# A change to a kernel

A Trainium2 kernel in raw Bass. Each change is traced through the code before it is run; then its result is given, and at the end why.

## The inputs

From the reference program:

~~~python
kernel_name = 'mk_sandwich_d1_jaxref_r4_f94bd4'
~~~

The reference program's inputs, by name, type and shape:

~~~text
L0_attn_hidden_states: float32 [4, 1024, 256]
L0_attn_Wq: float32 [256, 256]
L0_attn_Wk: float32 [256, 256]
L0_attn_Wv: float32 [256, 256]
L0_attn_Wb: float32 [4, 256]
L0_attn_conv_q: float32 [256, 4]
L0_attn_conv_k: float32 [256, 4]
L0_attn_conv_v: float32 [256, 4]
L0_attn_fir_s: float32 [4, 64, 3]
L0_attn_fir_m: float32 [4, 64, 15]
L0_attn_fir_l: float32 [4, 64, 63]
L0_attn_gate_w: float32 [4, 5, 256]
L0_attn_gate_b: float32 [4, 5]
L0_attn_log_temp: float32 [4, 1]
L0_attn_eps_param: float32 [4, 1]
L0_attn_norm_w: float32 [64]
L0_attn_Wo: float32 [256, 256]
L0_ffn_W_r: float32 [256, 256]
L0_ffn_W_k: float32 [256, 256]
L0_ffn_W_v: float32 [256, 256]
L0_ffn_mu_r: float32 [256]
L0_ffn_mu_k: float32 [256]
~~~

## The kernel

This version passes the check below. Parts that the changes do not touch are left out, as marked.

~~~python
from contextlib import ExitStack
import concourse.bass as bass
from concourse import mybir
F32 = mybir.dt.float32
ALU = mybir.AluOpType
ACT = mybir.ActivationFunctionType
AX = mybir.AxisListType.X
P = 128
B, L, D, H = 4, 1024, 256, 4
DK = D // H
C = 64
N = L // C
HALVES = D // P
PAIRS = H // 2
U = PAIRS * B
G4 = B
BLK = B * N
TAPS = 4
PAD = TAPS - 1
LP = L + PAD
NG = 6
BAND = C // 2
ROWS = 2 * P - C
LONG, SHORT = (0, 96), (48, 96)
LEAD = 8
RING = LEAD + 1
EARLY = 6
FIRST = -14
GROUP = 4
GROUPS = N // GROUP
HALF = C // 2
QTR = C // 4
KQ = ("k0", "k1", "q0", "q1")
GC = 16
NB = 4
NF = 3
TILES = D // 4
PER = GC // 4
ROW = NF * C
FPAIRS = 2
FG = D // GC
# ... lines 42 to 44 left out
NONE = 4
NCONST = C_ONE + NONE
NSMALL = 3 * HALVES * TAPS + 2 * HALVES + 1 + PAIRS * 5 + 2 * PAIRS
def build(nc, x, out, wgate, consts, smalls, wq, wk, wv, wo, wr, wfk, wfv, fl, fms):
    ctx = ExitStack()
    with ctx:
# ... lines 51 to 54 left out
        xnT_dram = nc.dram_tensor("xnT_scratch", (P, HALVES, B, LP), F32, kind="Internal").ap()
        v_dram = nc.dram_tensor("v_scratch", (N, C, PAIRS, B, P), F32, kind="Internal").ap()
        g_dram = nc.dram_tensor("gram_scratch", (N, P, U * C), F32, kind="Internal").ap()
        y_dram = nc.dram_tensor("solved_scratch", (GROUPS, P, HALF * HALF), F32, kind="Internal").ap()
        beta_dram = nc.dram_tensor("beta_scratch", (GROUPS, P, HALF), F32, kind="Internal").ap()
# ... lines 60 to 63 left out
        ones = cst[:, C_ONE:C_ONE + NONE]
# ... lines 65 to 76 left out
        gates = sb("gates", [P, NG, PAIRS, BLK])
        gmax = sb("gmax", [P, PAIRS, BLK])
        fir = sb("fir", [P, DK, PAIRS, BLK])
        fir_flat = fir.rearrange("p d r w -> p (d r w)")
        A_V = BLK * D
        A_T = NB * NF * C * GC
        arena = sb("arena", [P, A_V + A_T])
        vwin = arena[:, 0:A_V].rearrange("p (c w) -> p c w", w=BLK)
# ... lines 85 to 96 left out
        M_TILES = L // P
        SA = 2 * M_TILES * D + HALVES * LP + HALVES * (C + L) + N * PAIRS * DK
# ... lines 99 to 101 left out
        xa2 = [carve(seq, sa, M_TILES, D), carve(fir_flat, sx, M_TILES, D)]
        xna = carve(seq, sa, M_TILES, D)
        xnT2 = [carve(seq, sa, HALVES, LP), carve(fir_flat, sx, HALVES, LP)]
        vT = carve(seq, sa, HALVES, C + L)
        vb2 = [carve(seq, sa, N // 2, PAIRS, P), carve(fir_flat, sx, N // 2, PAIRS, P)]
        gT = carve(fir_flat, sx, 2 * P)
        sf = [0]
        fprod = carve(seq, sf, 2 * FPAIRS, 2 * ROW)
        fsum = carve(seq, sf, 2 * FPAIRS, P)
# ... lines 111 to 113 left out
        xwin, cv, sq, G_tok = carve(arena, low, 2 * HALVES, B, C + PAD), carve(arena, low, 4, B, C), carve(arena, low, 2 * U, C), carve(arena, low, 2 * U, C)
# ... lines 115 to 117 left out
        ssel = carve(seq, rest_, RING, 2, U)
        beta_T, beta_blk, d2_blk = carve(seq, rest_, PAIRS, P), carve(seq, rest_, GROUPS, HALF), carve(seq, rest_, 1, HALF)
        kq, atT = [], []
        for i in range(RING):
            whole, at = (arena, low) if i < 3 else (seq, rest_) if i < EARLY else (arena, high)
            kq.append(carve(whole, at, 2 * U, C).rearrange("p (u i) t -> p u i t", i=2))
# ... lines 124 to 139 left out
        mv_a = sb("mv_a", [P, M_TILES, 2])
        ve_a = sb("ve_a", [P, M_TILES])
        rs_a = sb("rs_a", [P, M_TILES])
# ... lines 143 to 151 left out
        bank = [ctx.enter_context(nc.psum_tensor(f"bank{i}", [P, 512], F32)) for i in range(8)]
        s = {n: sem(n) for n in (
            "consts_in", "wv_in", "small_in", "wgate_in", "weights_in", "half_set", "pads_set",
            "xa_even_first_in", "xa_even_last_in", "xa_odd_first_in", "xa_odd_last_in", "a_stats", "a_rs", "a_normed", "a_xT", "a_xT_out", "xT_even_stored", "xT_odd_stored", "a_proj",
# ... lines 156 to 158 left out
            "toep_zero", *(f"toep{i}_in" for i in range(NB)), "fir_mm", "fir_prod", "fir_add", "fir_sum", "fir_turn", "fir_out", "fgate_mm", "fgate",
            "beta_mm", "beta_T", "beta_out", "beta_in",
            "state_zero", "banks_ready", "window_even_in", "window_odd_in", "v_in", "x_in", *(f"{k}_{x}" for k in ("proj", "tap", "conv", "silu", "square") for x in KQ),
            "sumsq_k", "sumsq_q", "ssel", "norms", "vp", "ov", "ktr", "ktok", "gram_0", "gram_1", "at_0", "at_1",
# ... lines 163 to 172 left out
        N_W = 6
        def rows_in_sem(b, h):
            return s[("xa_odd_" if b % 2 else "xa_even_") + ("last_in" if h else "first_in")]
        def grp(g):
            return slice(G4 * g, G4 * g + G4)
        def slot_of(n):
            return n % RING
        def group_first(n):
            g, last = divmod(n + LEAD, GROUP)
            return g if last == GROUP - 1 and g < GROUPS and n + LEAD >= 0 else None
        def solving(n):
# ... lines 184 to 192 stand in the diff
            return ap.rearrange("p (u k) -> p u k", k=k)
        @block.sync
        def _(sp):
            xam = [x[b].rearrange("(m p) c -> p m c", p=P) for b in range(B)]
            def rows_of(b, h):
                if b >= 2:
                    sp.wait_ge(s["a_normed"], 8 * (b - 2) + 4 * h + 4)
                sp.dma_start(xa2[b % 2][:, 4 * h:4 * h + 4], xam[b][:, 4 * h:4 * h + 4]).then_inc(rows_in_sem(b, h), 16)
            rows_of(0, 0)
            sp.dma_start(cst[:, :], consts).then_inc(s["consts_in"], 16)
            rows_of(0, 1)
# ... lines 204 to 208 left out
            for key, src in (("q", wq), ("k", wk), ("o", wo), ("r", wr), ("fk", wfk), ("fv", wfv)):
                sp.dma_start(w[key][:, :, :], src.rearrange("(h p) d -> p h d", p=P)).then_inc(s["weights_in"], 16)
# ... lines 211 to 238 left out
            def window_in(m):
                if m >= N:
                    return
                if m >= 2:
                    for x in KQ:
                        sp.wait_ge(s["proj_" + x], m - 1)
                for hf in range(HALVES):
                    sp.dma_start(xwin4[:, m % 2, hf], xnT_dram[:, hf, :, C * m:C * m + C + PAD]).then_inc(
                        s["window_odd_in" if m % 2 else "window_even_in"], 16)
            def values_in(n):
                if n == 0:
                    sp.wait_ge(s["fir_mm"], TILES)
# ... lines 251 to 254 left out
            def rows_in(n):
                if n == 0:
                    sp.wait_ge(s["fir_mm"], TILES)
# ... lines 258 to 312 left out
            for pr in range(PAIRS):
                for q in range(4):
                    hh, half = divmod(q, 2)
                    dst = bass.AP(beta_dram.tensor, beta_dram.offset + HALF * (16 * half + 8 * hh + G4 * pr),
                                  [[HALF, B], [HALF * P // GROUP, N], [1, HALF]])
                    sp.dma_start(dst, beta_T[0:BLK, pr, HALF * q:HALF * q + HALF]).then_inc(s["beta_out"], 16)
# ... lines 319 to 326 left out
            sp.wait_ge(s["fir_mm"], TILES // 2)
# ... lines 328 to 331 left out
            def chunk_step(n):
                m = n + LEAD
                if FIRST <= n < FIRST + 4:
                    toep_late(n)
                if -1 <= n and n + 2 <= N:
                    values_in(n + 1)
                if 0 <= m < N:
# ... lines 339 to 342 left out
                if 0 <= n + 2 < N and n + 2 >= 0:
# ... lines 344 to 348 left out
                if -1 <= n and n + 1 < N:
                    rows_in(n + 1)
            for n in range(FIRST, N + 1):
                chunk_step(n)
            sp.wait_ge(s["stored"], 64 * N)
        @block.gpsimd
        def _(pool):
            pool.memset(neg_half[:, :], -0.5).then_inc(s["half_set"], 1)
            pool.memset(powers[:, 0], 0.5).then_inc(s["half_set"], 1)
            pool.memset(powers[:, 1], -0.5).then_inc(s["half_set"], 1)
            for i in range(2):
                pool.memset(xnT2[i][:, :, 0:PAD], 0.0).then_inc(s["pads_set"], 1)
            pool.memset(vT[:, :, 0:C], 0.0).then_inc(s["pads_set"], 1)
            half8 = neg_half[:, 0:U].rearrange("p (a u) -> p a u", a=1)
            pool.wait_ge(s["half_set"], 3)
# ... lines 364 to 372 stand in the diff
                pair = slice(2 * (h % FPAIRS), 2 * (h % FPAIRS) + 2)
                parts = fprod[:, pair, :].rearrange("p q (f w) -> p q f w", f=NF)
                pool.wait_ge(s["fir_prod"], 2 * h + 2)
                if h >= FPAIRS:
                    pool.wait_ge(s["fir_turn"], 2 * (h - FPAIRS) + 2)
                pool.tensor_tensor(fsum[:, pair, :], parts[:, :, 1], parts[:, :, 2], ALU.add).then_inc(s["fir_add"], 1)
                pool.wait_ge(s["fir_add"], h + 1)
                pool.tensor_tensor(fsum[:, pair, :], fsum[:, pair, :], parts[:, :, 0], ALU.add).then_inc(s["fir_sum"], 1)
            for h in range(HALF_PAIRS):
                fir_sum(h)
            def fir_sums(n, i):
                fir_sum(late_pair(n, i))
            def scan_zero(n):
                pool.wait_ge(s["fir_mm"], TILES)
# ... lines 387 to 393 left out
            def row_gate(g, n):
                return gates[:, g, :, :].rearrange("p r (b n) -> p (r b) n", n=N)[:, :, bass.ds(n, 1)]
            def norms(n):
                pool.wait_ge(s["ssel"], n + 1)
                pool.wait_ge(s["norms"], 2 * n)
                pool.wait_ge(s["vp"], n)
                pool.tensor_tensor(rk, ssel[:, slot_of(n)], powers[:, :, :], ALU.pow).then_inc(s["norms"], 1)
                pool.wait_ge(s["norms"], 2 * n + 1)
                pool.wait_ge(s["o1"], n)
                pool.tensor_tensor(qs.rearrange("p a (u o) -> p (a u) o", o=1), row_gate(3, n),
                                   rk[:, 1].rearrange("p (u o) -> p u o", o=1), ALU.mult).then_inc(s["norms"], 1)
            def direct(n):
                pool.wait_ge(s["v_in"], 32 * n + 32)
                local = fir[:, :, :, :].rearrange("p d r (b n) -> p (r b) d n", n=N)[:, :, :, n:n + 1]
                pool.wait_ge(s["o2"], n)
                if n == 0:
                    pool.wait_ge(s["fir_out"], TILES // 4)
                pool.tensor_tensor(ov, v_c, row_gate(4, n).broadcast_to((P, U, DK)), ALU.mult).then_inc(s["ov"], 1)
# ... lines 412 to 423 left out
            def solve_column(g, j):
# ... lines 425 to 434 left out
                pool.tensor_tensor(part, below, above, ALU.mult).then_inc(s["solve"], 1)
# ... lines 436 to 463 left out
            def chunk_step(n):
# ... lines 465 to 469 left out
                now, before, ahead = 0 <= n < N, 0 <= n - 1, 0 <= n + 1 < N
# ... lines 471 to 488 left out
            for n in range(FIRST, N + 1):
                chunk_step(n)
        @block.scalar
        def _(act):
# ... lines 493 to 495 left out
            def a_xT_out(b, q):
                act.wait_ge(s["a_xT"], b * 4 + q + 1)
# ... lines 498 to 501 left out
                act.activation(xnT2[b % 2][:, :, PAD + 256 * q:PAD + 256 * q + 256],
                               bank[q % 2][:, :].rearrange("p (h t) -> p h t", h=HALVES), ACT.Copy).then_inc(s["a_xT_out"], 1)
            def a_tap(b, i):
                act.wait_ge(s["a_proj"], b * 8 + i + 1)
                act.wait_ge(s["a_vT"], b * 8 + (i - 1 if i >= 2 else 0))
                act.activation(cva[:, i % 2, :], bank[2 + i % 2][:, PAD:PAD + 256], ACT.Copy,
                               scale=conv_w[:, 2, i % 2, PAD:PAD + 1]).then_inc(s["a_tap"], 1)
# ... lines 509 to 514 left out
            def a_win_out(b, i):
                act.wait_ge(s["a_win"], b * 8 + i + 1)
                act.activation(vwin[:, P * (i % 2):P * (i % 2) + P, bass.ds(b * N + 4 * (i // 2), 4)],
                               bank[4 + i % 2][:, :].rearrange("p (k c) -> p c k", k=4), ACT.Copy).then_inc(s["a_win_out"], 1)
            def a_vb(b, i):
# ... lines 520 to 523 left out
                act.activation(vb2[b % 2][:, 2 * q:2 * q + 2, pr, :],
                               bank[4 + pr][:, :].rearrange("p (n two c) -> p n two c", two=2, c=P)[:, :, 1, :], ACT.Copy).then_inc(s["a_vb"], 1)
            def a_gT_out(b):
                act.wait_ge(s["a_gate"], b + 1)
                act.wait_ge(s["a_gturn"], b)
                act.activation(gT, bank[6][:, 0:2 * P], ACT.Copy).then_inc(s["a_gT"], 1)
# ... lines 530 to 579 left out
            act.wait_ge(s["a_win"], 8 * B)
            act.wait_ge(s["a_gturn"], B)
            for par in ("even", "odd"):
                act.wait_ge(s[f"xT_{par}_stored"], 16 * 2)
                act.wait_ge(s[f"vb_{par}_stored"], 64 * 2)
            for pr in range(PAIRS):
                act.wait_ge(s["fgate_mm"], pr + 1)
                act.activation(fgate[:, pr, :], bank[6 + pr][:, 0:2 * ROW], ACT.Copy).then_inc(s["fgate"], 1)
            act.wait_ge(s["beta_mm"], 1)
            for pr in range(PAIRS):
                act.activation(beta_T[0:BLK, pr, :], bank[6 + pr][0:BLK, 2 * ROW:2 * ROW + P], ACT.Copy).then_inc(s["beta_T"], 1)
# ... lines 591 to 597 stand in the diff
                fir_block(HALF_PAIRS // 2 - 1 + n - FIRST)
# ... lines 599 to 605 stand in the diff
                act.wait_ge(s["conv_" + KQ[t]], 3 * m + 3)
                if m >= EARLY and m < RING:
                    act.wait_ge(s["fir_mm"], TILES)
                if m >= RING:
                    act.wait_ge(s["omm"], m - RING + 1)
                act.activation(kq[slot_of(m)][:, grp(g), kind, :], cv[:, t], ACT.Silu).then_inc(s["silu_" + KQ[t]], 1)
            def square(m, t):
                kind, g = t // 2, t % 2
                act.wait_ge(s["silu_" + KQ[t]], m + 1)
                act.wait_ge(s["sumsq_" + "kq"[kind]], m)
                act.activation(sq[:, U * kind + G4 * g:U * kind + G4 * g + G4, :], kq[slot_of(m)][:, grp(g), kind, :],
                               ACT.Square).then_inc(s["square_" + KQ[t]], 1)
            def gram_out(m, g):
# ... lines 619 to 622 left out
                act.activation(G_tok4[:, m % 2, grp(g), :], units(bank[2][:, :], P)[:, :, 0:C], ACT.Copy).then_inc(s[f"g_tok_{g}"], 1)
            def ktok_out(n):
                act.wait_ge(s["ktr"], n + 1)
                act.wait_ge(s["state"], n)
                act.activation(k_tok, units(bank[0][:, :]), ACT.Copy).then_inc(s["ktok"], 1)
            def low_out(n):
# ... lines 629 to 632 left out
                act.activation(Q_low[:, :, 0:QTR], bank[3][:, 0:U * QTR].rearrange("p (u k) -> p u k", k=QTR), ACT.Copy).then_inc(s["q_low"], 1)
            def off_out(n):
                act.wait_ge(s["off_a"], n + 1)
                act.wait_ge(s["off_b"], n)
                act.activation(Q_off, bank[3][:, 0:U * HALF].rearrange("p (u k) -> p u k", k=HALF), ACT.Copy).then_inc(s["q_off"], 1)
            def u_out(n):
                act.wait_ge(s["umm"], n * 1 + 1)
                act.activation(ut, units(bank[4][:, :]), ACT.Copy).then_inc(s["ut"], 1)
            def state_out(n):
                act.wait_ge(s["state"], n * 1 + 1)
                act.wait_ge(s["omm"], n * 1 + 1)
                act.activation(S, units(bank[7][:, :]), ACT.Copy).then_inc(s["S"], 1)
# ... lines 645 to 647 left out
            def oT_out(n):
                act.wait_ge(s["oT_mm"], n * 1 + 1)
                act.activation(oT, units(bank[4][:, :]), ACT.Copy, scale=norm_w[:, 0:1]).then_inc(s["oT"], 1)
            def xf_out(n):
                act.wait_ge(s["xT"], n * 1 + 1)
                act.wait_ge(s["halo"], n * 1 + 1)
                for hf in range(HALVES):
                    act.activation(xf[:, hf, :, 1:], bank[4][:, 256 * hf:256 * hf + 256].rearrange("p (b t) -> p b t", b=B),
                                   ACT.Copy).then_inc(s["xf"], 1)
            def values(n):
# ... lines 658 to 660 left out
                for u in range(U):
                    last = act.activation(vp[:, u, :], v_c[:, u, :], ACT.Copy, scale=rk[:, 0, u:u + 1])
# ... lines 663 to 675 left out
            def chunk_step(n):
                if FIRST <= n <= FIRST + 8:
                    fir_blocks(n)
                m = n + LEAD
                lead, now, before, ahead = 0 <= m < N, 0 <= n < N, 0 <= n - 1, 0 <= n + 1 < N
# ... lines 681 to 722 left out
            for n in range(FIRST, N + 1):
                chunk_step(n)
        @block.vector
        def _(dve):
            def a_row_stats(b, h):
                tiles = range(4 * h, 4 * h + 4)
                done = 6 * b + 3 * h
                dve.wait_ge(rows_in_sem(b, h), 16 * (b // 2) + 16)
                if b:
                    dve.wait_ge(s["a_normed"], 8 * (b - 1) + 4 * h + 4)
                for m in tiles:
                    last = nc.vector.bn_stats(stats_a[:, m, :], xa2[b % 2][:, m, :])
                last.then_inc(s["a_stats"], 1)
                dve.wait_ge(s["a_stats"], done + 1)
                for m in tiles:
                    last = nc.vector.bn_aggr(mv_a[:, m, :], stats_a[:, m, :])
                last.then_inc(s["a_stats"], 1)
# ... lines 740 to 752 stand in the diff
                        if j == 0:
                            dve.wait_ge(s["small_in"], 16)
                            dve.wait_ge(s["a_tap"], b * 8 + 2 * q + i + 1)
                        else:
                            dve.wait_ge(s["a_conv"], b * 24 + 6 * q + 2 * (j - 1) + i + 1)
                        nc.vector.scalar_tensor_tensor(cva[:, i, :], bank[2 + i][:, j:j + 256],
                                                       conv_w[:, 2, i, j:j + 1], cva[:, i, :],
                                                       ALU.mult, ALU.add).then_inc(s["a_conv"], 1)
            def a_gates(b):
                dve.wait_ge(s["a_gturn"], b + 1)
                dst = gates.rearrange("p g r (b j k two) -> p b g r j k two", b=B, two=2, k=2)
# ... lines 764 to 772 left out
            def sequence(b):
                if 0 <= b < B:
                    a_conv(b, 0)
                    a_conv(b, 1)
                if 0 <= b + 1 < B:
                    a_row_stats(b + 1, 0)
                if 0 <= b < B:
                    a_conv(b, 2)
                if 0 <= b + 1 < B:
                    a_row_stats(b + 1, 1)
                if 0 <= b < B:
# ... lines 784 to 794 stand in the diff
                ins.then_inc(s["g_step"], 1)
                dve.wait_ge(s["g_step"], steps[0])
            mixing = gates[:, 0:5]
            mx4 = gmax[:, :, :].rearrange("p r (w o) -> p o r w", o=1).broadcast_to((P, 5, PAIRS, BLK))
            def gates_shifted():
                dve.wait_ge(s["a_gate_out"], 8 * B)
                dve.wait_ge(s["g_exp"], 1)
                then(nc.vector.tensor_scalar(mix_eps[:, :], mix_eps[:, :], 0.0, 0.2, ALU.max, ALU.min))
                then(nc.vector.tensor_scalar(mix_scale[:, :], mix_eps[:, :], -5.0, 1.0, ALU.mult, ALU.add))
                for g in range(5):
                    for pr in range(PAIRS):
                        last = nc.vector.tensor_scalar(gates[:, g, pr, :], gates[:, g, pr, :], gb[:, pr, g:g + 1],
                                                       inv_temp[:, pr:pr + 1], ALU.add, ALU.mult)
                then(last)
                then(nc.vector.tensor_reduce(gmax[:, :, :], mixing.rearrange("p g r w -> p r w g"), AX, ALU.max))
                then(nc.vector.tensor_tensor(mixing, mixing, mx4, ALU.subtract))
# ... lines 811 to 817 left out
            for pr in range(PAIRS):
                last = nc.vector.tensor_scalar(gmax[:, pr, :], gmax[:, pr, :], mix_scale[:, pr:pr + 1], None, ALU.mult)
            then(last)
            then(nc.vector.tensor_tensor(mixing, mixing, mx4, ALU.mult))
# ... lines 822 to 824 left out
            then(nc.vector.tensor_scalar(gates[:, 5], gates[:, 5], 0.5, 0.5, ALU.mult, ALU.add))
# ... lines 826 to 833 left out
            def fir_product(q):
                dve.wait_ge(s["fir_mm"], q + 1)
                if q >= 2 * FPAIRS:
                    dve.wait_ge(s["fir_sum"], (q - 2 * FPAIRS) // 2 + 1)
                nc.vector.tensor_tensor(fprod[:, q % (2 * FPAIRS), :], bank[fir_bank(q)][:, 0:2 * ROW], fgate[:, q // (TILES // 2), :],
                                        ALU.mult).then_inc(s["fir_prod"], 1)
            for q in range(TILES // 2):
                fir_product(q)
            def fir_products(n, i):
                fir_product(2 * late_pair(n, i))
                fir_product(2 * late_pair(n, i) + 1)
            def over(ap, u=G4):
                return ap.rearrange("p (o k) -> p o k", o=1).broadcast_to((ap.shape[0], u, C))
            def per_row(ap, g=None):
# ... lines 848 to 854 stand in the diff
                    else:
                        dve.wait_ge(s["conv_" + KQ[t]], 3 * n + j)
                    nc.vector.scalar_tensor_tensor(cv[:, t], ps[:, :, j:j + C], conv_w[:, 1 - t // 2, t % 2, j:j + 1],
                                                   cv[:, t], ALU.mult, ALU.add).then_inc(s["conv_" + KQ[t]], 1)
            def sumsq_out(m):
                dve.wait_ge(s["sumsq_k"], m + 1)
                dve.wait_ge(s["sumsq_q"], m + 1)
                if m >= RING:
                    dve.wait_ge(s["norms"], 2 * (m - RING) + 1)
                sums = bank[1][:, 0:2 * U * NONE].rearrange("p (u w) -> p u w", w=NONE)[:, :, 0:1]
                nc.vector.tensor_scalar(ssel[:, slot_of(m)].rearrange("p a (u o) -> p (a u) o", o=1), sums, L2EPS, None,
                                        ALU.add).then_inc(s["ssel"], 1)
            def at_parts(m, g):
                dve.wait_ge(s[f"gram_{g}"], m + 1)
                if 5 <= m < RING:
                    dve.wait_ge(s["fir_mm"], TILES)
                if m >= RING:
                    dve.wait_ge(s["omm"], m - RING + 1)
                nc.vector.tensor_tensor(atT[slot_of(m)][:, grp(g)], units(bank[2][:, :], P)[:, :, C:P], over(up),
                                        ALU.mult).then_inc(s[f"at_{g}"], 1)
            def blocks_scaled(g):
                dve.wait_ge(s["beta_in"], 16)
                dve.wait_ge(s["g_blk_in"], 16 * 4 * GROUP * (g + 1))
# ... lines 878 to 882 left out
                nc.vector.tensor_tensor(d2_blk[:, 0], d2_blk[:, 0], beta_blk[:, g], ALU.mult).then_inc(s["d2"], 1)
                dve.wait_ge(s["d2"], 3 * g + 3)
                by_row = d2_blk.rearrange("p a (i o) -> p (a i) o", o=1).broadcast_to((P, HALF, QTR))
                nc.vector.scalar_tensor_tensor(G_blk, G_blk, -1.0, by_row, ALU.mult, ALU.mult).then_inc(s["g_scaled"], 1)
# ... lines 887 to 890 left out
            def low_in(n):
# ... lines 892 to 894 left out
                nc.vector.tensor_tensor(right, right, bank[3][:, 0:U * HALF].rearrange("p (v k) -> p v k", k=QTR),
                                        ALU.subtract).then_inc(s["low_in"], 1)
                dve.wait_ge(s["low_in"], 2 * n + 1)
                nc.vector.transpose(Y_tok4[:, n % 2, :, 0:HALF], W_u4[:, n % 2, :, 0:HALF]).then_inc(s["low_in"], 1)
            def off_in(n):
# ... lines 900 to 902 left out
                nc.vector.tensor_tensor(corner, corner, bank[3][:, U * HALF:2 * U * HALF].rearrange("p (u k) -> p u k", k=HALF),
                                        ALU.subtract).then_inc(s["w_u"], 1)
            def rest_in(n):
# ... lines 906 to 908 left out
                nc.vector.tensor_tensor(rest, vp, units(bank[4][:, :]), ALU.subtract).then_inc(s["rest"], 1)
            def o_scaled(n):
# ... lines 911 to 913 left out
                nc.vector.tensor_tensor(o1, units(bank[5][:, :]), per_row(qs), ALU.mult).then_inc(s["o1"], 1)
# ... lines 915 to 919 left out
            def o_meansq(n):
# ... lines 921 to 923 left out
                nc.vector.tensor_scalar(oms[:, 0], oms[:, 0], 1.0 / DK, EPS, ALU.mult, ALU.add).then_inc(s["oms"], 1)
            def o_normed(n):
                dve.wait_ge(s["ro"], n * 1 + 1)
                dve.wait_ge(s["oT_mm"], n * 1)
                nc.vector.tensor_tensor(o_n, o2, per_row(ro), ALU.mult).then_inc(s["on"], 1)
# ... lines 929 to 941 left out
            def row_norm(n, i, dst, src, name):
                for j in range(2):
                    last = nc.vector.tensor_scalar(dst[:, j, :], src[:, j, :], mv[:, i, j, 0:1], rs[:, i, j:j + 1],
                                                   ALU.subtract, ALU.mult)
# ... lines 946 to 963 left out
            def shifted(n):
# ... lines 965 to 967 left out
                for hf in range(HALVES):
                    nc.vector.tensor_tensor(dx[:, hf].rearrange("p (b t) -> p b t", b=B), xf[:, hf, :, 1:],
                                            xf[:, hf, :, 0:C], ALU.subtract).then_inc(s["dx"], 1)
            def mix(n, i, dst):
# ... lines 972 to 974 left out
                for hf in range(HALVES):
                    nc.vector.scalar_tensor_tensor(dst[:, hf].rearrange("p (b t) -> p b t", b=B),
                                                   dx[:, hf].rearrange("p (b t) -> p b t", b=B), mu[:, i, hf:hf + 1],
                                                   xf[:, hf, :, 0:C], ALU.mult, ALU.add).then_inc(s[("mix_r", "mix_k")[i]], 1)
            def ffn_out(n):
# ... lines 980 to 982 left out
                nc.vector.scalar_tensor_tensor(f2, th, 1.0, bank[6][:, :].rearrange("p (j c) -> p j c", j=2),
                                               ALU.add, ALU.mult).then_inc(s["f2"], 1)
# ... lines 985 to 991 left out
            def chunk_step(n):
# ... lines 993 to 995 left out
                m = n + LEAD
                lead, now, before, ahead = 0 <= m < N, 0 <= n < N, 0 <= n - 1, 0 <= n + 1 < N
# ... lines 998 to 1041 left out
            for n in range(FIRST, N + 1):
                chunk_step(n)
        @block.tensor
        def _(pe):
            mm = nc.tensor.matmul
            pe.wait_ge(s["consts_in"], 16)
            def a_xT(b, q):
                pe.wait_ge(s["a_normed"], b * 8 + 2 * q + 2)
                if 4 * b + q >= 2:
                    pe.wait_ge(s["a_xT_out"], b * 4 + q - 1)
                for hf in range(HALVES):
                    for k in range(2):
                        last = nc.tensor.transpose(bank[q % 2][:, 256 * hf + P * k:256 * hf + P * k + P],
                                                   xna[:, 2 * q + k, P * hf:P * hf + P], ident)
                last.then_inc(s["a_xT"], 1)
            def a_proj(b, q):
                pe.wait_ge(s["wv_in"], 16)
                pe.wait_ge(s["a_xT_out"], b * 4 + q + 1)
                for oh in range(2):
                    if b or q:
                        pe.wait_ge(s["a_conv"], b * 24 + 6 * (q - 1) + 5 + oh)
                    for kh in range(HALVES):
                        last = mm(bank[2 + oh][:, 0:PAD + 256], w["v"][:, kh, P * oh:P * oh + P],
                                  xnT2[b % 2][:, kh, 256 * q:256 * q + 256 + PAD], start=(kh == 0), stop=(kh == 1))
# ... lines 1066 to 1076 left out
            def a_gate(b):
# ... lines 1078 to 1081 left out
                for kh in range(HALVES):
                    for j in range(4):
                        last = mm(bank[6][32 * j:32 * j + 32, 0:2 * P], w_gate[:, kh, :],
                                  xnT2[b % 2][:, kh, PAD + 256 * j:PAD + 256 * j + 256], start=(kh == 0), stop=(kh == 1))
# ... lines 1086 to 1091 left out
            def sequence(b):
                if 0 <= b < B:
                    a_xT(b, 0)
                    a_xT(b, 1)
                    a_proj(b, 0)
                    a_xT(b, 2)
# ... lines 1098 to 1100 left out
                    a_xT(b, 3)
# ... lines 1102 to 1107 left out
                    a_win(b, 4)
                    a_win(b, 5)
                    a_win(b, 6)
                    a_win(b, 7)
            for b in range(B):
                sequence(b)
            pe.wait_ge(s["a_win_out"], 8 * B)
            pe.wait_ge(s["a_gate_out"], 8 * B)
            pe.wait_ge(s["a_conv"], 24 * B)
            pe.wait_ge(s["a_vb"], 8 * B)
            def fir_tile(q):
# ... lines 1119 to 1128 stand in the diff
                out_ = bank[fir_bank(q)][:, 0:2 * ROW].rearrange("p (f k s t) -> p k s f t", f=NF, k=2, s=2)
                for hh in range(2):
                    for i in range(2):
                        d = 2 * dp + i
                        cin = (GC // 2) * hh + d % (GC // 2)
                        last = mm(out_[HH[i], hh], vwin[:, P * pr + 64 * hh + d, :],
                                  toep[:, g % NB, :, :, cin, :], start=True, stop=True)
# ... lines 1136 to 1144 stand in the diff
                for f in range(NF):
                    for i in range(2):
                        last = mm(bank[6 + pr][HH[i], P * f:P * f + P], gates[:, 2 - f, pr, :], ident, start=True, stop=True)
                last.then_inc(s["fgate_mm"], 1)
            def beta_turn():
                for pr in range(PAIRS):
                    pe.wait_ge(s["fgate"], pr + 1)
                    last = mm(bank[6 + pr][0:BLK, 2 * ROW:2 * ROW + P], gates[:, 5, pr, :], ident, start=True, stop=True)
                last.then_inc(s["beta_mm"], 1)
            for h in range(HALF_PAIRS):
                if h == 1:
# ... lines 1156 to 1160 left out
                fir_tile(2 * h + 1)
                if h >= 2:
                    fir_turn(2 * (h - 2))
                    fir_turn(2 * (h - 2) + 1)
            def fir_tiles(n, i):
                fir_tile(2 * late_pair(n, i))
                fir_tile(2 * late_pair(n, i) + 1)
            def fir_turns(n, i):
                fir_turn(2 * (late_pair(n, i) - 2))
                fir_turn(2 * (late_pair(n, i) - 2) + 1)
            def banks_cleared(n):
# ... lines 1172 to 1178 stand in the diff
                last.then_inc(s["banks_ready"], 1)
            def proj(m, kind, g):
                if m == 0 and kind == 0:
                    pe.wait_ge(s["weights_in"], 16 * N_W)
                    pe.wait_ge(s["fir_prod"], TILES // 2)
# ... lines 1184 to 1210 stand in the diff
                            last = mm(bank[1][q.start + t.start:q.start + t.stop, NONE * (U * kind + u):NONE * (U * kind + u) + NONE],
                                      sq[q, U * kind + u, t], ones[q], start=True, stop=True)
                last.then_inc(s["sumsq_" + "kq"[kind]], 1)
# ... lines 1214 to 1221 stand in the diff
                        last = mm(bank[0][q, C * u:C * u + C], kq[slot_of(n)][q, u, 0, :], rstack[q], start=True, stop=True)
                last.then_inc(s["ktr"], 1)
            def gram(m, g):
                if m == 0 and g == 0:
                    pe.wait_ge(s["fir_prod"], TILES // 2)
                pe.wait_ge(s["silu_" + KQ[g]], m + 1)
                pe.wait_ge(s["silu_" + KQ[2 + g]], m + 1)
                pe.wait_ge(s[f"g_tok_{1 - g}"], m + g)
                for u in range(G4):
                    for q in HH:
                        last = mm(bank[2][q, P * u:P * u + P], kq[slot_of(m)][q, G4 * g + u, 0, :],
                                  kq[slot_of(m)][q, G4 * g + u], start=True, stop=True)
                last.then_inc(s[f"gram_{g}"], 1)
            QUARTERS = [(hh, half, slice(C * hh + HALF * half, C * hh + HALF * half + HALF)) for half in range(2) for hh in range(2)]
            def low_first(n):
# ... lines 1237 to 1240 left out
                for u in range(U):
                    for hh, half, rows in QUARTERS:
                        upper = slice(rows.start, rows.start + QTR)
                        last = mm(bank[3][rows, QTR * u:QTR * u + QTR], G_low4[upper, n % 2, u], Y_tok4[upper, n % 2, u, HALF * half:HALF * half + QTR],
                                  start=True, stop=True)
                last.then_inc(s["low_a"], 1)
            def low_second(n):
                pe.wait_ge(s["q_low"], n + 1)
                pe.wait_ge(s["turned"], n + 1)
                for u in range(U):
                    for hh, half, rows in QUARTERS:
                        right = W_u4[rows, n % 2, u].rearrange("p (h e k) -> p h e k", e=2, k=QTR)[:, :, 1, :]
                        last = mm(bank[3][rows, HALF * u:HALF * u + HALF].rearrange("p (h k) -> p h k", k=QTR), Q_low[rows, u], right,
                                  start=True, stop=True)
                last.then_inc(s["low_b"], 1)
            def off_first(n):
                pe.wait_ge(s["low_in"], 2 * n + 2)
                for u in range(U):
                    for hh in range(2):
                        top, low = slice(C * hh, C * hh + HALF), slice(C * hh + HALF, C * hh + C)
                        last = mm(bank[3][low, HALF * u:HALF * u + HALF], G_off4[top, n % 2, u], Y_tok4[top, n % 2, u, 0:HALF],
                                  start=True, stop=True)
                last.then_inc(s["off_a"], 1)
            def off_second(n):
                pe.wait_ge(s["q_off"], n + 1)
                pe.wait_ge(s["low_in"], 2 * n + 2)
                for u in range(U):
                    for hh in range(2):
                        top, low = slice(C * hh, C * hh + HALF), slice(C * hh + HALF, C * hh + C)
                        last = mm(bank[3][top, HALF * (U + u):HALF * (U + u) + HALF], Q_off[low, u], W_u4[low, n % 2, u, HALF:C],
                                  start=True, stop=True)
                last.then_inc(s["off_b"], 1)
            def scan_k(n):
# ... lines 1274 to 1277 left out
                for u in range(U):
                    for q in HH:
                        last = mm(bank[4][q, C * u:C * u + C], kq[slot_of(n)][q, u, 0, :], S[q, u, :], start=True, stop=True)
                last.then_inc(s["ks_mm"], 1)
            def scan_u(n):
                pe.wait_ge(s["w_u"], n + 1)
                pe.wait_ge(s["rest"], n + 1)
                for u in range(U):
                    for q in HH:
                        last = mm(bank[4][q, C * u:C * u + C], W_u4[q, n % 2, u, :], rest[q, u, :], start=True, stop=True)
                last.then_inc(s["umm"], 1)
            def scan_state(n):
                pe.wait_ge(s["ut"], n + 1)
                pe.wait_ge(s["ktok"], n + 1)
                for u in range(U):
                    for q in HH:
                        last = mm(bank[7][q, C * u:C * u + C], k_tok[q, u, :], ut[q, u, :], start=False, stop=False,
                                  skip_group_check=True)
                last.then_inc(s["state"], 1)
            def scan_o(n):
                pe.wait_ge(s["at_0"], n + 1)
# ... lines 1299 to 1306 stand in the diff
                    for q in HH:
                        last = mm(bank[5][q, C * u:C * u + C], atT[slot_of(n)][q, u, :], ut[q, u, :], start=False, stop=True)
                last.then_inc(s["omm"], 1)
            def o_turn(n):
                pe.wait_ge(s["on"], n + 1)
                pe.wait_ge(s["xf"], 2 * n)
                for u in range(U):
                    for q in HH:
                        last = mm(bank[4][q, C * u:C * u + C], o_n[q, u, :], rstack[q], start=True, stop=True)
                last.then_inc(s["oT_mm"], 1)
            def tokens(lhs, wt, dst, k_first=0):
                for j in range(2):
                    for kh in range(HALVES):
                        last = mm(dst[:, 256 * j:256 * j + 256], lhs[:, kh, P * j:P * j + P], wt[:, kh, :],
                                  start=(kh == 0), stop=(kh == 1))
# ... lines 1322 to 1326 left out
            def x_turn(n):
                pe.wait_ge(s["xn2"], n + 1)
                pe.wait_ge(s["ut"], min(n + 2, N))
# ... lines 1330 to 1333 left out
                                                   xn2[:, j, P * hf:P * hf + P], ident)
                last.then_inc(s["xT"], 1)
            def ffn_k(n):
                pe.wait_ge(s["mix_k"], 2 * n + 2)
                pe.wait_ge(s["t1"], n + 1)
                pe.wait_ge(s["o1"], min(n + 2, N))
                for oh in range(2):
                    for kh in range(HALVES):
                        last = mm(bank[5][:, 256 * oh:256 * oh + 256], w["fk"][:, kh, P * oh:P * oh + P], xk[:, kh, :],
                                  start=(kh == 0), stop=(kh == 1))
                last.then_inc(s["kmm"], 1)
            def ffn_r(n):
                pe.wait_ge(s["mix_r"], 2 * n + 2)
                pe.wait_ge(s["f2"], n * 1)
                tokens(xr, w["r"], bank[6]).then_inc(s["rmm"], 1)
            def ffn_v(n):
                pe.wait_ge(s["ka"], n * 1 + 1)
                pe.wait_ge(s["th"], n * 1 + 1)
                tokens(ka, w["fv"], bank[6]).then_inc(s["vmm"], 1)
            def chunk_step(n):
                if FIRST <= n < FIRST + 8:
                    fir_tiles(n, 0)
                    fir_turns(n, 0)
                    fir_tiles(n, 1)
                    fir_turns(n, 1)
                if n == FIRST + 8:
                    fir_turns(n, 0)
# ... lines 1361 to 1363 left out
                m = n + LEAD
                lead, now, before, ahead = 0 <= m < N, 0 <= n < N, 0 <= n - 1, 0 <= n + 1 < N
# ... lines 1366 to 1406 left out
            for n in range(FIRST, N + 1):
# ... lines 1408 to 1418 left out
def kernel(**inputs):
# ... lines 1420 to 1449 left out
    a = {k: nc.dram_tensor(k, v.shape, F32, kind="ExternalInput").ap() for k, v in arrays.items()}
    out = nc.dram_tensor("out", (B, L, D), F32, kind="ExternalOutput").ap()
# ... lines 1452 to 1455 left out
~~~

## The check

Each version is built for the chip and then run in the instruction-level simulator with its race detector on. The run must end, and the outputs must be finite and agree with the reference within bounds. A version can fail by a data race, a semaphore race, a deadlock, NaN or inf, wrong values, a read of memory that it has not written, or a refusal by the build. The simulator fills memory that was never written with NaN and refuses most reads of bytes that still belong to an earlier tile.

## Change 1, to the kernel above

~~~diff
--- before.py
+++ after.py
@@ -184,9 +184,7 @@
             return group_first(n - 1)
         HALF_PAIRS = TILES // 4
         def fir_bank(q):
-            return q % 4 if q < TILES // 2 else 6 + q % 2
-        def proj_bank(m, t):
-            return bank[(3, 5)[t % 2] if t >= 2 and m < EARLY else t % 2]
+            return q % 4 if q < TILES // 2 else (3, 6, 7)[(q - TILES // 2) % 3]
         def late_pair(n, i):
             return HALF_PAIRS + 2 * (n - FIRST) + i
         def units(ap, k=C):
@@ -364,9 +362,18 @@
             def a_power(b, h):
                 pool.wait_ge(s["a_stats"], 6 * b + 3 * h + 3)
                 pool.tensor_tensor(rs_a[:, 4 * h:4 * h + 4], ve_a[:, 4 * h:4 * h + 4], neg_half[:, 0:4], ALU.pow).then_inc(s["a_rs"], 1)
+            def a_norm(b, q):
+                pool.wait_ge(s["a_rs"], 2 * b + q // 2 + 1)
+                if b:
+                    pool.wait_ge(s["a_xT"], 4 * (b - 1) + q + 1)
+                for m in (2 * q, 2 * q + 1):
+                    pool.tensor_scalar(xna[:, m, :], xa2[b % 2][:, m, :], mv_a[:, m, 0:1], rs_a[:, m:m + 1],
+                                       ALU.subtract, ALU.mult).then_inc(s["a_normed"], 1)
             for b in range(B):
                 for h in range(2):
                     a_power(b, h)
+                    a_norm(b, 2 * h)
+                    a_norm(b, 2 * h + 1)
                 if b < 2:
                     pool.memset(toep[:, 2 * b:2 * b + 2], 0.0).then_inc(s["toep_zero"], 1)
             def fir_sum(h):
@@ -591,7 +598,7 @@
             def fir_block(m):
                 act.wait_ge(s["fir_turn"], 4 * m + 4)
                 act.activation(fir[:, 8 * (m % 8):8 * (m % 8) + 8, m // 8, :],
-                               bank[4][:, :].rearrange("p (d w) -> p d w", w=BLK), ACT.Copy).then_inc(s["fir_out"], 1)
+                               bank[4 + m % 2][:, :].rearrange("p (d w) -> p d w", w=BLK), ACT.Copy).then_inc(s["fir_out"], 1)
             for m in range(HALF_PAIRS // 2 - 1):
                 fir_block(m)
             def fir_blocks(n):
@@ -599,7 +606,7 @@
             def tap(m, t):
                 act.wait_ge(s["proj_" + KQ[t]], m + 1)
                 act.wait_ge(s["silu_" + KQ[t]], m)
-                act.activation(cv[:, t], proj_bank(m, t)[:, 0:B * (C + PAD)].rearrange("p (b t) -> p b t", b=B)[:, :, PAD:],
+                act.activation(cv[:, t], bank[t % 2][:, 0:B * (C + PAD)].rearrange("p (b t) -> p b t", b=B)[:, :, PAD:],
                                ACT.Copy, scale=conv_w[:, 1 - t // 2, t % 2, PAD:PAD + 1]).then_inc(s["tap_" + KQ[t]], 1)
             def silu(m, t):
                 kind, g = t // 2, t % 2
@@ -740,13 +747,6 @@
                 dve.wait_ge(s["a_stats"], done + 2)
                 nc.vector.tensor_scalar(ve_a[:, 4 * h:4 * h + 4].rearrange("p (m o) -> p m o", o=1), mv_a[:, 4 * h:4 * h + 4, 1:2], EPS, None,
                                         ALU.add).then_inc(s["a_stats"], 1)
-            def a_norm(b, q):
-                dve.wait_ge(s["a_rs"], 2 * b + q // 2 + 1)
-                if b:
-                    dve.wait_ge(s["a_xT"], 4 * (b - 1) + q + 1)
-                for m in (2 * q, 2 * q + 1):
-                    nc.vector.tensor_scalar(xna[:, m, :], xa2[b % 2][:, m, :], mv_a[:, m, 0:1], rs_a[:, m:m + 1],
-                                            ALU.subtract, ALU.mult).then_inc(s["a_normed"], 1)
             def a_conv(b, q):
                 for j in range(PAD):
                     for i in range(2):
@@ -784,11 +784,6 @@
                     a_gates(b)
                     gates_shift(b)
                     a_conv(b, 3)
-                if 0 <= b + 1 < B:
-                    a_norm(b + 1, 0)
-                    a_norm(b + 1, 1)
-                    a_norm(b + 1, 2)
-                    a_norm(b + 1, 3)
             steps = [0]
             def then(ins):
                 steps[0] += 1
@@ -848,7 +843,7 @@
                 v = ap.rearrange("p a (u o) -> p (a u) o", o=1)
                 return v.broadcast_to((P, U, C)) if g is None else v[:, grp(g)].broadcast_to((P, G4, C))
             def conv(n, t):
-                ps = proj_bank(n, t)[:, 0:B * (C + PAD)].rearrange("p (b t) -> p b t", b=B)
+                ps = bank[t % 2][:, 0:B * (C + PAD)].rearrange("p (b t) -> p b t", b=B)
                 for j in range(PAD):
                     if j == 0:
                         dve.wait_ge(s["tap_" + KQ[t]], n + 1)
@@ -1119,10 +1114,11 @@
                 g, pr, dp = q // PER, q // (TILES // 2), q % (TILES // 2)
                 if q % PER == 0:
                     pe.wait_ge(s[f"toep{g % NB}_in"], 64 * (g // NB + 1))
-                if q >= TILES // 2 + 2:
-                    pe.wait_ge(s["fir_prod"], q - 1)
-                elif q >= TILES // 2:
+                if q >= TILES // 2 + 3:
+                    pe.wait_ge(s["fir_prod"], q - 2)
+                elif q > TILES // 2:
                     pe.wait_ge(s["beta_T"], PAIRS)
+                elif q == TILES // 2:
                     pe.wait_ge(s["fir_prod"], TILES // 2)
                 elif q >= 4:
                     pe.wait_ge(s["fir_prod"], q - 3)
@@ -1136,9 +1132,9 @@
                 last.then_inc(s["fir_mm"], 1)
             def fir_turn(q):
                 pe.wait_ge(s["fir_sum"], q // 2 + 1)
-                if q % 4 == 0 and q >= 4:
-                    pe.wait_ge(s["fir_out"], q // 4)
-                nc.tensor.transpose(bank[4][:, P * (q % 4):P * (q % 4) + P], fsum[:, q % (2 * FPAIRS), :],
+                if q % 4 == 0 and q >= 8:
+                    pe.wait_ge(s["fir_out"], q // 4 - 1)
+                nc.tensor.transpose(bank[4 + q // 4 % 2][:, P * (q % 4):P * (q % 4) + P], fsum[:, q % (2 * FPAIRS), :],
                                     ident).then_inc(s["fir_turn"], 1)
             def fir_gates(pr):
                 pe.wait_ge(s["g_step"], G_STEPS)
@@ -1172,7 +1168,6 @@
                 pe.wait_ge(s["fir_prod"], TILES)
                 pe.wait_ge(s["fir_out"], TILES // 4)
                 pe.wait_ge(s["state_zero"], 1)
-                pe.wait_ge(s["conv_q0"], 3 * EARLY)
                 for z in (7, 3):
                     for hf in range(HALVES):
                         last = mm(bank[z][:, 256 * hf:256 * hf + 256], ident, xf[:, 0, 0:B, 0:C], start=True, stop=True)
@@ -1184,27 +1179,20 @@
                 if kind == 0:
                     pe.wait_ge(s["window_odd_in" if m % 2 else "window_even_in"], 32 * (m // 2 + 1))
                     if m >= 1:
-                        pe.wait_ge(s["conv_" + KQ[g if m <= EARLY else 2 + g]], 3 * m)
+                        pe.wait_ge(s["conv_" + KQ[2 + g]], 3 * m)
                         pe.wait_ge(s["ssel"], m)
                     if g == 0:
                         pe.wait_ge(s["ktok"], max(m - LEAD + 1, 0))
-                elif m < EARLY:
-                    pe.wait_ge(s["window_odd_in" if m % 2 else "window_even_in"], 32 * (m // 2 + 1))
-                    if m == 0:
-                        pe.wait_ge(s["weights_in"], 16 * N_W)
-                        pe.wait_ge(s["fir_prod"], TILES // 2)
-                    else:
-                        pe.wait_ge(s["conv_" + KQ[2 + g]], 3 * m)
                 else:
                     pe.wait_ge(s["conv_" + KQ[g]], 3 * m + 3)
                 for kh in range(HALVES):
-                    last = mm(proj_bank(m, 2 * kind + g)[:, 0:B * (C + PAD)], w["kq"[kind]][:, kh, P * g:P * g + P],
+                    last = mm(bank[g][:, 0:B * (C + PAD)], w["kq"[kind]][:, kh, P * g:P * g + P],
                               xwin4[:, m % 2, kh], start=(kh == 0), stop=(kh == 1))
                 last.then_inc(s["proj_" + KQ[2 * kind + g]], 1)
             def sumsq(m, kind):
                 for x in KQ[2 * kind:2 * kind + 2]:
                     pe.wait_ge(s["square_" + x], m + 1)
-                pe.wait_ge(s["conv_" + ("k1" if m < EARLY else "q1")], 3 * m + 3)
+                pe.wait_ge(s["conv_q1"], 3 * m + 3)
                 for u in range(U):
                     for t in (slice(0, HALF), slice(HALF, C)):
                         for q in HH:
@@ -1214,8 +1202,7 @@
             def k_turn(n):
                 pe.wait_ge(s["silu_k0"], n + 1)
                 pe.wait_ge(s["silu_k1"], n + 1)
-                m = min(n - 1 + LEAD, N - 1)
-                pe.wait_ge(s["conv_" + ("k0" if m < EARLY else "q0")], 3 * m + 3)
+                pe.wait_ge(s["conv_q0"], 3 * min(n - 1 + LEAD, N - 1) + 3)
                 pe.wait_ge(s["ktok"], n)
                 for u in range(U):
                     for q in HH:
@@ -1299,8 +1286,6 @@
                 pe.wait_ge(s["at_1"], n + 1)
                 pe.wait_ge(s["ut"], n + 1)
                 pe.wait_ge(s["t1"], n)
-                if n == 0:
-                    pe.wait_ge(s["conv_q1"], 3 * EARLY)
                 for u in range(U):
                     for q in HH:
                         mm(bank[5][q, C * u:C * u + C], kq[slot_of(n)][q, u, 1, :], S[q, u, :], start=True, stop=False)
~~~

### Trace

1. Hunks in order.
 - `fir_bank`: late tiles use banks 3, 6, 7 in rotation instead of 6, 7. `proj_bank` is gone.
 - Pool gains `a_norm` (reads xa2, mv_a, rs_a; writes xna; increments a_normed) after each `a_power`.
 - `fir_block` reads `bank[4 + m % 2]`.
 - `tap` and `conv` read `bank[t % 2]`.
 - DVE loses `a_norm` and its four calls.
 - `fir_tile` gets new waits on fir_prod and beta_T.
 - `fir_turn` alternates banks 4 and 5, with fir_out lagging one block more.
 - `banks_cleared` drops the conv_q0 wait.
 - `proj` drops the m < EARLY branches; `sumsq` and `k_turn` wait on q only.
 - `scan_o` drops the conv_q1 wait.

2. Late FIR banks, with TILES = 64.
 - q=28..31 use banks 0..3. q=32 uses 3, q=33 uses 6, q=34 uses 7, q=35 uses 3, q=63 (31 % 3 = 1) uses 6.
 - q=32 waits `fir_prod` 32, so product 31 has read bank 3.
 - q=33 waits `beta_T` 2. Both activations, which read columns 384:512 of banks 6 and 7, have finished. The fgate reads came earlier on the same strict FIFO engine, and `beta_turn` waited for them too. q=34 takes bank 7 under the same wait.
 - q=35 waits fir_prod 33, meaning product 32 has left bank 3. q=36 waits 34: product 33, bank 6. q=63 waits 61: product 60, whose bank is (28 % 3 = 1) 6.
 - Each reuse has exactly its previous reader behind it. DVE uses the same `fir_bank`.

3. Does bank 3 have another user while late tiles run?
 - `proj` is now on `bank[g]`, 0 or 1. `gram` is on 2, `sumsq` on 1, turns on 4 and 5.
 - The low and off solves use bank 3, but `banks_cleared` writes 7 and 3 after `fir_prod` TILES, which covers all late reads.
 - The dropped conv_q0 wait guarded q0 projections in bank 3. None are there now.

4. Turn banks.
 - Turns 0..3 fill bank 4, turns 4..7 fill bank 5, and turn 8 returns to bank 4 with `fir_out` 8//4-1 = 1, so block 0 was read. Turn 12 waits 2, block 1, bank 5. Turn 60 (bank 4+15%2 = 5) waits 14, meaning block 13, bank 5.
 - Act block m waits fir_turn 4m+4 and reads bank 4 + m%2. The two sides agree.
 - First use of bank 5: window turns and vb used banks 4 and 5. PE waits `a_win_out` 8B and `a_vb` 8B before FIR, so both are drained.
 - First scan use of bank 5: `scan_o` lost conv_q1, which guarded q1 projections in bank 5. What remains is fir block 15's read, and `banks_cleared` waits `fir_out` 16 on PE. Its call line is left out; the function sets bank 7's state, into which `scan_state` accumulates with start=False.

5. Could the FIR loop now block?
 - q=35 waits product 32, which needs fir_sum (32-4)//2+1 = 15. Pool sum 14 needs fir_turn 2*12+2 = 26, and PE issued 28 turns in the prologue. That is reachable.
 - Old q=35 waited 34; the new wait is weaker. `fir_out` waits are weaker too. q=33's beta_T was already demanded at q=32 before, and it depends only on Act following beta_mm.
 - Act prologue blocks 0..6 need 28 turns; block 7 at n=-14 needs 32, and PE issues turns 28..31 in that step. The counts close.

6. Projections for early m.
 - m=0 comes at n=-8. proj k waits weights and fir_prod 32, so banks 0 and 1 are free of tiles 28 and 29.
 - q then waits `conv_k` 3m+3 = 3 before overwriting bank g. Both conv and tap of k have read it, since conv follows tap through its wait.
 - m=1: k waits conv_q 3 and ssel 1. Middle m=5: k waits conv_q 15, q waits conv_k 18. m=15: 45 and 48. tap and conv use t%2 and proj uses g; t=2 and g=0 both give bank 0.
 - The window and weights waits removed for q are carried by kind 0 in the same m, provided k is issued first, which the conv_k wait requires in any case.

7. sumsq and bank 1.
 - sumsq k of m=0 previously waited conv_k1. It now waits conv_q1 3, so q1 has left bank 1 before the sums overwrite it. The next k1 waits ssel m.
 - Can PE hang by issuing sumsq(m,0) before proj q? The printed branch for m ≥ EARLY already had the same waits. The step order, lines 1366-1406, is left out; an order that depends on EARLY there cannot be seen.
 - k_turn at n ≥ 0 has m ≥ 7 > EARLY, so its wait value and semaphore are unchanged.

8. Could early q conv now cross the FIR work at n=-8..-6?
 - PE issues fir tiles first in its step, then projections. The old code needed three of DVE's four products before any conv of that step could be fed. The new code needs no more, as tiles 34+4k and 35+4k wait for less. conv_k needs proj k only; q needs conv_k. No new backward edge is visible.

9. Pool `a_norm` reads.
 - mv_a: DVE's bn_aggr is finished at a_stats 6b+3h+2, and Pool waits +3 in a_power. rs_a: the same engine wrote it, and the Trainium skill's GPSIMD page warns that consecutive Pool instructions are no barrier between cores; the wait `a_rs` 2b+q//2+1 separates them. For b=0, h=0, q=0,1 it is 1; q=2,3 gives 2; b=3, q=3 gives 8.
 - xa2 rows: a_stats follows DVE's wait on the row DMA, so the bytes have landed.

10. Pool `a_norm` writes and the reverse edges.
 - xna tiles 2q, 2q+1 for b ≥ 1 wait a_xT 4(b-1)+q+1, the increment on the last transpose of that q. b=1, q=0 is 1; b=3, q=3 is 12.
 - Overwriting mv_a and ve_a: DVE's row stats of b wait a_normed 8(b-1)+4h+4, i.e. Pool's tiles of that half. Overwriting rs_a: a_power(b,h) waits those stats, transitively after the old reads.
 - SP refills xa2[b%2] after a_normed 8(b-2)+4h+4. DVE's own reads precede that through a_stats.
 - The increment order over tiles 0..7 is unchanged, and Pool is the sole incrementer, so PE's `b*8+2q+2` keeps its meaning.

11. Are all four batches normalized once, and can this cycle?
 - Pool loops b=0..3, h=0,1, calling q=2h and 2h+1: 32 increments, as before. DVE still issues stats for b+1, with the b=0 call among left out lines.
 - Pool at b=1 waits a_xT of b=0, needing a_normed 2..8 already issued and a_xT_out from Act. PE's a_proj of b=0 up to q=2 needs DVE a_conv(0, 0) and a_conv(0, 1), which precede DVE's stats wait on a_normed 4, and that count comes from Pool's norms of b=0. No cycle.
 - The toep memset for b=0 now follows norm 0, with b=1 after norm 1. It is delayed, but norm 1 needs only batches 0 and 1, whose rows are not gated on toep.

12. Legality and aliasing.
 - `pool.tensor_scalar` has SBUF fp32 operands and [P,1] scalars, with no PSUM. It is elementwise and within what Pool can reach; the Trainium skill gives no rule against it.
 - fprod and fsum take 1536+512 = 2048 columns, exactly xa2[0]. Their first writes follow fir_mm, and PE had waited all a_normed by then.

13. Weighing. No fault was found. The riskiest new access is Pool's read of `rs_a` just after its own pow together with its write of xna, closed by `pool.wait_ge(s["a_rs"], ...)` and `pool.wait_ge(s["a_xT"], ...)`. Next is bank 3 shared between tiles 31, 32 and 35, closed by fir_prod 32 and q-2. Residual risk lies in unseen chunk-step order. The forecast is a pass.

Verdict before the run: it passes the check (chance of passing: 88 in 100).

### Result

The version passed the check.

## Why change 1 passed

A near version deadlocked:

~~~text
DeadlockException: Deadlock detected!
simulate(): machine quiescent with 5 timeline(s) still parked — deadlock:
  Core 0: PE waits for DVE, DVE waits for PE.
  Core 0: PE is stuck at I-7240 (EventSemaphore, just before kernel.py:1219): fir_prod (Sem139) is 60 and must be >= 64. DVE I-4202 (TensorTensor, kernel.py:841) would add 1, but comes 4 instructions after I-4196, where DVE is stuck; 3 more instructions would add to it.
  Core 0: DVE is stuck at I-4196 (EventSemaphore, just before kernel.py:868): sumsq_k (Sem176) is 0 and must be >= 1. PE I-7272 (Matmult, kernel.py:1219) would add 1, but comes 32 instructions after I-7240, where PE is stuck; 15 more instructions would add to it.
[cut]
~~~

From that version to this one (the hunks that bear on the fault; 14 others are left out):

~~~diff
--- before.py
+++ after.py
@@ -186,9 +185,5 @@
         HALF_PAIRS = TILES // 4
         def fir_bank(q):
-            return q % 4 if q < TILES // 2 else 6 + q % 2
-        def proj_bank(m, t):
-            return bank[(3, 5)[t % 2] if t >= 2 and m < FREE else t % 2]
-        def sum_bank(m):
-            return bank[6 if m < FREE else 1]
+            return q % 4 if q < TILES // 2 else (3, 6, 7)[(q - TILES // 2) % 3]
         def late_pair(n, i):
             return HALF_PAIRS + 2 * (n - FIRST) + i
@@ -865,5 +857,5 @@
                 if m >= RING:
                     dve.wait_ge(s["norms"], 2 * (m - RING) + 1)
-                sums = sum_bank(m)[:, 0:2 * U * NONE].rearrange("p (u w) -> p u w", w=NONE)[:, :, 0:1]
+                sums = bank[1][:, 0:2 * U * NONE].rearrange("p (u w) -> p u w", w=NONE)[:, :, 0:1]
                 nc.vector.tensor_scalar(ssel[:, slot_of(m)].rearrange("p a (u o) -> p (a u) o", o=1), sums, L2EPS, None,
                                         ALU.add).then_inc(s["ssel"], 1)
@@ -1209,13 +1193,9 @@
                 for x in KQ[2 * kind:2 * kind + 2]:
                     pe.wait_ge(s["square_" + x], m + 1)
-                if m < FREE:
-                    pe.wait_ge(s["fir_prod"], TILES)
-                    pe.wait_ge(s["ssel"], m)
-                else:
-                    pe.wait_ge(s["conv_q1"], 3 * m + 3)
+                pe.wait_ge(s["conv_q1"], 3 * m + 3)
                 for u in range(U):
                     for t in (slice(0, HALF), slice(HALF, C)):
                         for q in HH:
-                            last = mm(sum_bank(m)[q.start + t.start:q.start + t.stop, NONE * (U * kind + u):NONE * (U * kind + u) + NONE],
+                            last = mm(bank[1][q.start + t.start:q.start + t.stop, NONE * (U * kind + u):NONE * (U * kind + u) + NONE],
                                       sq[q, U * kind + u, t], ones[q], start=True, stop=True)
                 last.then_inc(s["sumsq_" + "kq"[kind]], 1)
~~~

The easiest break is the first `sumsq`, issued while late FIR tiles are still running. PE and DVE each run a fixed program order, so a PE wait ahead of that `sumsq` may not need a DVE product that DVE issues after `sumsq_out(0)`.

Here `sumsq` waits only on the squares and `pe.wait_ge(s["conv_q1"], 3 * m + 3)`, which is 3 for m = 0. It writes `bank[1]`. The late `fir_bank` returns only 3, 6 or 7, so these sums need no wait on late products. The `conv_q1` wait shows that the projection has left bank 1.

The near version put early sums in bank 6, which its late even tiles also used, and guarded them with `pe.wait_ge(s["fir_prod"], TILES)`. Its message shows PE needing 64 with `fir_prod` at 60. The other four products stand behind DVE's wait for `sumsq_k` 1, and PE's `sumsq` matmul stands behind PE's own wait.

That 60 fits 32 prologue products plus seven steps of four. The last four would belong to n = -7. The rule comes from the code's two program orders, confirmed by the message. The kernel before this change also kept sums in bank 1, behind `conv_k1` for early m, so it had no such wait.

On a chip. No chip run of this version is shown, and a pass in the simulator leaves that open.

The trace in hindsight. Step 7 decided it: the sums stay in bank 1 behind `conv_q1`, with step 2 placing late tiles in 3, 6 and 7. It did not spell out that a `fir_prod` wait there would close a cycle.

Step 8 is false in "three of DVE's four products". Old tile 35+4k waited for 34+4k products, reaching index 33+4k, which is two of that step's four. The new wait, 33+4k, needs one. Its conclusion stands.

Steps 7 and 13 left the chunk-step order open, and steps 4 and 11 noted left-out calls. The pass settles these for the simulator only. Step 12 compares sizes, while the carve offsets are left out.

To carry over. When PSUM banks are reassigned between overlapping phases, check that each guard wait placed on one engine needs only increments that the other engine issues before its own wait on the guarded result.
